# A change to a kernel

A Trainium2 kernel in Tile for eight cores. Each change is traced through the code before it is run; then its result is given, and at the end why.

## The inputs

From the reference program:

~~~python
kernel_name = 'mk_decoder_preln_d1_seqx_r4_97a4d4'
~~~

The reference program's inputs, by name, type and shape, before any split over the cores:

~~~text
x: bfloat16 [1, 2048, 256]
ctx_768: bfloat16 [1, 1601, 192]
L0_attn_wavelengths: bfloat16 [128]
L0_attn_phase_bias: bfloat16 [128]
L0_attn_Wq: bfloat16 [128, 256]
L0_attn_bq: bfloat16 [128]
L0_attn_Wk: bfloat16 [128, 256]
L0_attn_bk: bfloat16 [128]
L0_attn_Wv: bfloat16 [128, 256]
L0_attn_bv: bfloat16 [128]
L0_attn_Wo: bfloat16 [256, 128]
L0_attn_bo: bfloat16 [256]
L0_xattn_Wq: bfloat16 [256, 256]
L0_xattn_bq: bfloat16 [256]
L0_xattn_Wk: bfloat16 [192, 256]
L0_xattn_bk: bfloat16 [256]
L0_xattn_Wv: bfloat16 [192, 256]
L0_xattn_bv: bfloat16 [256]
L0_xattn_W1: bfloat16 [256, 512]
L0_xattn_b1: bfloat16 [512]
L0_xattn_W2: bfloat16 [512, 256]
L0_xattn_b2: bfloat16 [256]
L0_ffn_W1: bfloat16 [8, 256, 1024]
L0_ffn_b1: bfloat16 [8, 1024]
L0_ffn_W2: bfloat16 [8, 1024, 256]
L0_ffn_b2: bfloat16 [8, 256]
L0_ffn_Wr: bfloat16 [256, 8]
L0_ffn_br: bfloat16 [8]
~~~

## The kernel

This version passes the check below.

~~~python
import math
import numpy as np
import ml_dtypes
import concourse.bass as bass
from concourse import mybir
BF = mybir.dt.bfloat16
F16 = mybir.dt.float16
F32 = mybir.dt.float32
ALU = mybir.AluOpType
ACT = mybir.ActivationFunctionType
AX = mybir.AxisListType
N_CORES = 8
SEQ = 2048
TOK = SEQ // N_CORES
D = 256
M_CTX = 1601
KT = 13
LAST = M_CTX - 12 * 128
HEADS = 16
E = 8
F = 1024
CAP = 64
MAGIC = 12582912.0
TWO_PI = 6.283185
EPS = 1e-5
def input_shard_spec():
    return {"x": (None, ("core_a", "core_b", "hbm"), None)}
def _consts():
    p = np.arange(128)
    ident = np.eye(128)
    tri = (p[:, None] < p[None, :]).astype(np.float32)
    ones = np.ones((128, 128))
    base = np.zeros((128, 8))
    base[0] = np.arange(8) * 256
    b = np.concatenate([ident, tri, ones, base], axis=1).astype(ml_dtypes.bfloat16)
    f = np.zeros((128, 32), np.float32)
    f[:, 0:8] = (p[:, None] // 16 == np.arange(8)[None, :])
    f[:, 8:16] = 8 - np.arange(8)
    s = np.arange(512)
    iota = np.tile(np.concatenate([s // CAP * 256 + s % CAP, np.arange(CAP)]), (128, 1)).astype(np.float16)
    return b, f, iota
def kernel(tc, ins, outs):
    nc = tc.nc
    out = outs[0]
    cb, cf, ci = _consts()
    cb_d = nc.inline_tensor(cb, name="const_bf")
    cf_d = nc.inline_tensor(cf, name="const_f")
    ci_d = nc.inline_tensor(ci, name="const_i")
    ET = mybir.EngineType
    from contextlib import ExitStack, contextmanager
    with ExitStack() as ctx:
        sb = ctx.enter_context(tc.tile_pool(name="sb", bufs=1))
        wk = ctx.enter_context(tc.tile_pool(name="wk", bufs=3))
        ps = ctx.enter_context(tc.tile_pool(name="ps", bufs=2, space=bass.MemoryType.PSUM))
        ctx.enter_context(tc.manual_schedule(engines={ET.PE, ET.Activation, ET.DVE, ET.SP}))
        bank = {}
        @contextmanager
        def banks(name, shape, bufs):
            with tc.tile_pool(name=name, bufs=bufs, space=bass.MemoryType.PSUM, reuse_waits="tile") as p:
                bank["pool"], bank["n"], bank["name"] = p, shape, name
                yield
        def hb(dt=F32):
            n = bank["n"]
            return bank["pool"].tile([128, n if dt == F32 else 2 * n], dt, tag="h", name=bank["name"])
        def pa(dt=F32):
            return ps.tile([128, 512 if dt == F32 else 1024], dt, tag="pa", name="pa", bufs=1)
        def pb(dt=F32):
            return ps.tile([128, 512 if dt == F32 else 1024], dt, tag="pb", name="pb", bufs=1)
        def mm(out, lhsT, rhs, start, stop):
            nc.tensor.matmul(out, lhsT=lhsT, rhs=rhs, start=start, stop=stop, skip_group_check=True)
        tr = nc.tensor.transpose
        V = nc.vector
        A = nc.scalar
        PL = nc.gpsimd
        sy, sa, pl = nc.sync, nc.scalar, nc.gpsimd
        def T(shape, name, dt=BF):
            return sb.tile(shape, dt, name=name)
        def load(eng, name, shape, src, dt=BF):
            t = T(shape, name, dt)
            eng.dma_start(out=t[:], in_=src)
            return t
        def col(ap):
            return ap.rearrange("(p o) -> p o", o=1)
        def row(ap):
            return ap.rearrange("(o d) -> o d", o=1)
        def kp(ap, p=128):
            return ap.rearrange("(t p) d -> p t d", p=p)
        x_bf = load(sy, "x_bf", [128, 2, D], kp(ins["x"][0]))
        wqkv = T([128, 3, D], "wqkv")
        cb0 = load(sa, "cb0", [128, 392], cb_d[:, :])
        ident, tri, ones, base = cb0[:, 0:128], cb0[:, 128:256], cb0[:, 256:384], cb0[:, 384:392]
        sa.dma_start(out=wqkv[:, 1, :], in_=ins["L0_attn_Wk"][:, :])
        pl.dma_start(out=wqkv[:, 2, :], in_=ins["L0_attn_Wv"][:, :])
        pl.dma_start(out=wqkv[:, 0, :], in_=ins["L0_attn_Wq"][:, :])
        vec = T([128, 5], "vec")
        for i, k in enumerate(("wavelengths", "phase_bias", "bk", "bq", "bv")):
            (sy if i < 3 else pl).dma_start(out=vec[:, i:i + 1], in_=col(ins["L0_attn_" + k]))
        A.preload_act_table_set("natural_log_exp_and_others")
        rows = T([1, 3, D], "rows")
        ctx_bf = T([128, KT, 192], "ctx_bf")
        cx = ins["ctx_768"][0]
        cxm = cx[0:1536].rearrange("(p t) d -> p t d", p=128)
        sy.dma_start(out=ctx_bf[:, 0:4, :], in_=cxm[:, 0:4])
        sy.dma_start(out=ctx_bf[:, 4:12, :], in_=cxm[:, 4:12])
        wkx = load(sy, "wkx", [96, 2, D], kp(ins["L0_xattn_Wk"], 96))
        sy.dma_start(out=ctx_bf[0:LAST, 12, :], in_=cx[1536:M_CTX])
        wo = load(sy, "wo", [128, 2, 128], kp(ins["L0_attn_Wo"]))
        wvx = load(sy, "wvx", [96, 2, D], kp(ins["L0_xattn_Wv"], 96))
        wqx = load(sy, "wqx", [128, 2, D], kp(ins["L0_xattn_Wq"]))
        cft = load(sy, "cft", [128, 32], cf_d[:, :], F32)
        vx = T([128, 8], "vx")
        pl.dma_start(out=rows[:, 1, :], in_=row(ins["L0_attn_bo"]))
        pl.dma_start(out=vx[:, 0:2], in_=ins["L0_xattn_bq"].rearrange("(t p) -> p t", p=128))
        wz = T([128, 512], "wz")
        V.memset(wz[:], 0.0)
        cc_ = T([128, 2], "cc_", F32)
        V.memset(cc_[:, 0:1], EPS)
        V.memset(cc_[:, 1:2], TWO_PI / 4)
        onesr = T([1, 128], "onesr")
        V.memset(onesr[:], 1.0)
        vxa = T([128, KT, HEADS, 17], "vxa")
        PL.memset(vxa[:, :, :, 16:17], 1.0)
        def warm(n, t=None, w=512):
            t = t or hb()
            for i in range(n):
                mm(t[:, 0:w], wz[:, 0:128], wz[:, 0:w], True, True)
        def stats(src):
            st = wk.tile([128, 6], F32, name="st")
            mv = wk.tile([128, 2], F32, name="mv")
            V.bn_stats(out=st[:], in_=src)
            V.bn_aggr(out=mv[:], in_=st[:])
            return mv
        def rstd_ln(mv):
            rs = wk.tile([128, 2], F32, name="rs")
            A.activation(out=rs[:, 0:1], in_=mv[:, 1:2], func=ACT.Ln, bias=cc_[:, 0:1])
            return rs
        def rstd(mv, rs=None):
            rs = rs or rstd_ln(mv)
            A.activation(out=rs[:, 1:2], in_=rs[:, 0:1], func=ACT.Exp, scale=-0.5)
            return rs
        def normalize(dst, src, mv, rs):
            V.tensor_scalar(out=dst, in0=src, scalar1=mv[:, 0:1], scalar2=rs[:, 1:2], op0=ALU.subtract, op1=ALU.mult)
        def tr2(dst, src):
            for k in range(2):
                tr(dst[:, k * 128:(k + 1) * 128], src[:, k * 128:(k + 1) * 128], ident)
        head = ExitStack()
        head.enter_context(banks("hd", 512, 6))
        wT = T([128, 3, 2, 128], "wT")
        xln = T([128, 2, D], "xln")
        xT = T([128, 2, 2, 128], "xT")
        warm(6)
        def w_tr(i):
            pw = hb(BF)
            for k in range(2):
                tr(pw[:, k * 128:(k + 1) * 128], wqkv[:, i, k * 128:(k + 1) * 128], ident)
            A.copy(out=wT[:, i].rearrange("p k h -> p (k h)"), in_=pw[:, 0:256])
        mv0 = stats(x_bf[:, 0, :])
        rs0 = rstd(mv0)
        mv1 = stats(x_bf[:, 1, :])
        rs1 = rstd(mv1)
        w_tr(1)
        A.preload_act_table_set("trig_and_small")
        normalize(xln[:, 0, :], x_bf[:, 0, :], mv0, rs0)
        normalize(xln[:, 1, :], x_bf[:, 1, :], mv1, rs1)
        av = T([128, 6], "av", F32)
        V.tensor_scalar(out=av[:, 4:5], in0=vec[:, 0:1], scalar1=1e-8, scalar2=2 * math.pi, op0=ALU.add, op1=ALU.mult)
        V.reciprocal(av[:, 0:1], av[:, 4:5])
        warm(2)
        for t in range(2):
            pt = hb(BF)
            tr2(pt, xln[:, t, :])
            V.tensor_copy(xT[:, t].rearrange("p k c -> p (k c)"), pt[:, 0:256])
        V.tensor_scalar(out=av[:, 1:2], in0=vec[:, 1:2], scalar1=1 / (2 * math.pi), scalar2=None, op0=ALU.mult)
        for i in range(2):
            V.scalar_tensor_tensor(out=av[:, 2 + i:3 + i], in0=vec[:, 2 + i:3 + i], scalar=av[:, 0:1], in1=av[:, 1:2], op0=ALU.mult, op1=ALU.add)
        w_tr(2)
        w_tr(0)
        wt = pb()
        warm(1, wt, 256)
        pK, pV, pQ = hb(), pa(), pb()
        for k in range(2):
            mm(pK[:, 0:256], wT[:, 1, k, :], xT[:, :, k, :], k == 0, k == 1)
        warm(1, wt, 256)
        for t in range(2):
            for k in range(2):
                mm(pV[:, t * 128:(t + 1) * 128], xT[:, t, k, :], wT[:, 2, k, :], k == 0, k == 1)
        for k in range(2):
            mm(pQ[:, 0:256], wT[:, 0, k, :], xT[:, :, k, :], k == 0, k == 1)
        exk = [T([128, 2, 128], "exk%d" % f) for f in range(2)]
        exv = T([128, 2, 128], "exv")
        qf = [T([128, 2, 128], "qf%d" % f) for f in range(2)]
        def features(p_, off, dst):
            u = wk.tile([128, 256], F32, name="u", bufs=2)
            kk = wk.tile([128, 256], F32, name="kk", bufs=2)
            ab = wk.tile([128, 256], F32, name="ab", bufs=2)
            V.tensor_scalar(out=u[:], in0=p_[:, 0:256], scalar1=av[:, 0:1], scalar2=off, op0=ALU.mult, op1=ALU.add)
            V.tensor_scalar(out=kk[:], in0=u[:], scalar1=MAGIC, scalar2=MAGIC, op0=ALU.add, op1=ALU.subtract)
            V.tensor_tensor(out=u[:], in0=u[:], in1=kk[:], op=ALU.subtract)
            V.scalar_tensor_tensor(out=ab[:], in0=u[:], scalar=-1.0, in1=u[:], op0=ALU.mult, op1=ALU.max)
            A.activation(out=dst[1][:].rearrange("p t c -> p (t c)"), in_=u[:], func=ACT.Sin, scale=TWO_PI)
            A.activation(out=dst[0][:].rearrange("p t c -> p (t c)"), in_=ab[:], func=ACT.Sin, scale=-TWO_PI, bias=cc_[:, 1:2])
        ctxT_ = T([128, 2, KT * 128], "ctxT")
        ctxT = ctxT_[0:96]
        ctxF = ctxT_[:].rearrange("p k c -> p (k c)")
        kTx = T([128, 2, KT * 128], "kTx")
        def ctx_tr_tail():
            px = hb(BF)
            for k in range(2):
                tr(px[0:96, k * 128:k * 128 + LAST], ctx_bf[0:LAST, 12, k * 96:(k + 1) * 96], ident[0:LAST, 0:LAST])
            V.tensor_copy(ctxT[:, :, 1536:M_CTX], px[0:96, 0:256].rearrange("p (k c) -> p k c", k=2)[:, :, 0:LAST])
        def ctx_k(c, g, eng, pk=None):
            pk = pk or hb()
            for k in range(2):
                mm(pk[:], wkx[:, k, g * 128:(g + 1) * 128], ctxT[:, k, c * 512:(c + 1) * 512], k == 0, k == 1)
            eng(out=kTx[:, g, c * 512:(c + 1) * 512], in_=pk[:])
        def ctx_k_tail(pk):
            for g in range(2):
                for k in range(2):
                    mm(pk[:, g * 128:g * 128 + LAST], wkx[:, k, g * 128:(g + 1) * 128], ctxT[:, k, 1536:M_CTX], k == 0, k == 1)
            V.tensor_copy(kTx[:, :, 1536:M_CTX], pk[:, 0:256].rearrange("p (k c) -> p k c", k=2)[:, :, 0:LAST])
        def ctx_v(t0, n, p_, eng):
            for i in range(n):
                for k in range(2):
                    mm(p_[:, i * 256:(i + 1) * 256], ctxT[:, k, (t0 + i) * 128:(t0 + i + 1) * 128], wvx[:, k, :], k == 0, k == 1)
            eng(out=vxa[:, t0:t0 + n, :, 0:16], in_=p_[:, 0:n * 256].rearrange("p (t h d) -> p t h d", t=n, h=HEADS))
        def ctx_v_tail(p_):
            for k in range(2):
                mm(p_[0:LAST, 0:256], ctxT[:, k, 1536:M_CTX], wvx[:, k, :], k == 0, k == 1)
            V.tensor_copy(vxa[0:LAST, 12, :, 0:16], p_[0:LAST, 0:256].rearrange("p (h d) -> p h d", h=HEADS))
        features(pK, av[:, 2:3], exk)
        A.copy(out=exv[:].rearrange("p t c -> p (t c)"), in_=pV[:, 0:256])
        woT = T([128, D], "woT")
        xb = T([128, 2, D], "xb", F32)
        bos = T([128, D], "bos", F32)
        vxf = T([128, 8], "vxf", F32)
        def ctx_tr_mm(c):
            px = hb(BF)
            for k in range(2):
                for t in range(4):
                    tr(px[0:96, k * 512 + t * 128:k * 512 + (t + 1) * 128], ctx_bf[:, c * 4 + t, k * 96:(k + 1) * 96], ident)
            return px
        pxs = [ctx_tr_mm(c) for c in range(3)]
        pwo = hb(BF)
        for t in range(2):
            tr(pwo[:, t * 128:(t + 1) * 128], wo[:, t, :], ident)
        A.copy(out=woT[:], in_=pwo[:, 0:256])
        warm(3, hb())
        features(pQ, av[:, 3:4], qf)
        A.preload_act_table_set("natural_log_exp_and_others")
        for c in range(3):
            V.tensor_copy(ctxT[:, :, c * 512:(c + 1) * 512], pxs[c][0:96, :].rearrange("p (k c) -> p k c", k=2))
        pbo = pa()
        mm(pbo[:, 0:256], vec[:, 4:5].to_broadcast([128, 128]), woT[:], True, False)
        mm(pbo[:, 0:256], onesr[:], rows[:, 1, :], False, True)
        A.copy(out=bos[:], in_=pbo[:, 0:256])
        ctx_tr_tail()
        wt = pb()
        warm(1, wt)
        evk = [T([128, 8, 256], "evk%d" % f) for f in range(2)]
        evv = T([128, 8, 256], "evv")
        w1x = T([128, 2, 512], "w1x")
        with tc.collective(replica_groups=[list(range(8))], shared_outs=[evk[0][:], evk[1][:], evv[:]], sems=3) as cc:
            pieces = [(evk[1], exk[1]), (evk[0], exk[0]), (evv, exv)]
            incs = [cc.remote_dma_broadcast_einops(d[:], s_[:].rearrange("p t c -> p (t c)"), remote_sem=cc.sems[i], repeat="R p f -> S p R f") for i, (d, s_) in enumerate(pieces)]
            for i, (d, s_) in enumerate(pieces):
                cc.wait_inc(cc.sems[i], incs[i], acquire=[d[:]])
        PL.tensor_copy(vxf[:, 0:2], vx[:, 0:2])
        for t in range(2):
            PL.tensor_tensor(out=xb[:, t, :], in0=x_bf[:, t, :], in1=bos[:], op=ALU.add)
        PL.tensor_copy(w1x[0:1, 0, 0:1], evv[0:1, 0, 0:1])
        sy.dma_start(out=w1x[:], in_=kp(ins["L0_xattn_W1"]))
        w2x = load(sy, "w2x", [128, 4, D], kp(ins["L0_xattn_W2"]))
        sy.dma_start(out=vx[:, 2:4], in_=ins["L0_xattn_bv"].rearrange("(t p) -> p t", p=128))
        sy.dma_start(out=vx[:, 4:8], in_=ins["L0_xattn_b1"].rearrange("(t p) -> p t", p=128))
        sy.dma_start(out=rows[:, 2, :], in_=row(ins["L0_xattn_b2"]))
        cit = load(sy, "cit", [128, 576], ci_d[:, :], F16)
        wr = load(sy, "wr", [128, 2, E], ins["L0_ffn_Wr"].rearrange("(t p) e -> p t e", p=128))
        brz = T([128, E], "brz")
        b2z = T([128, D], "b2z")
        ohT = T([128, 2, 128], "ohT")
        PL.memset(brz[:], 0.0)
        PL.memset(b2z[:], 0.0)
        PL.memset(ohT[:], 0.0)
        sy.dma_start(out=brz[0:1, :], in_=row(ins["L0_ffn_br"]))
        sy.dma_start(out=b2z[0:8, :], in_=ins["L0_ffn_b2"][:, :])
        b1r = load(sy, "b1r", [8, F], ins["L0_ffn_b1"][:, :])
        w1m = T([128, E, 2, F], "w1m")
        w2m = T([128, E, 8, D], "w2m")
        for e in range(0, E, 2):
            sy.dma_start(out=w1m[:, e:e + 2], in_=ins["L0_ffn_W1"][e:e + 2].rearrange("e (k p) f -> p e k f", p=128))
            sy.dma_start(out=w2m[:, e:e + 2], in_=ins["L0_ffn_W2"][e:e + 2].rearrange("e (j p) d -> p e j d", p=128))
        PT = T([128, 2, 16, 128], "PT")
        sums = T([128, 2, 17], "sums", F32)
        x1 = T([128, 2, D], "x1", F32)
        x1n = T([128, 2, D], "x1n")
        x1T = T([128, 2, 256], "x1T")
        qm = [T([128, 4, 4, 128], "qm0"), ctx_bf[:].rearrange("p t d -> p (t d)")[:, 0:2048].rearrange("p (a b c) -> p a b c", a=4, b=4)]
        def s1_dot(s, q, u0, n, f, start, stop):
            for j in range(n):
                r, hf = (u0 + j) // 2, (u0 + j) % 2
                mm(s[:, j * 128:(j + 1) * 128], evk[f][:, r, hf * 128:(hf + 1) * 128], qf[f][:, q, :], start and j == 0, stop and j == n - 1)
        def s1_scores(q, u0, n, s=None):
            if s is None:
                s = hb()
                s1_dot(s, q, u0, n, 1, True, False)
            s1_dot(s, q, u0, n, 0, False, True)
            A.activation(out=PT[:, q, u0:u0 + n, :].rearrange("p a b -> p (a b)"), in_=s[:, 0:n * 128], func=ACT.Exp, scale=1 / math.sqrt(128))
        def s1_pv(q, pO, u0, n):
            for kt in range(u0, u0 + n):
                r, hf = kt // 2, kt % 2
                mm(pO[:, 0:128], evv[:, r, hf * 128:(hf + 1) * 128], PT[:, q, kt, :], kt == 0, kt == 15)
                mm(pO[:, 128:129], PT[:, q, kt, :], ones[:, 0:1], False, kt == 15)
        oT = T([128, 2, 128], "oT")
        rsum = T([128, 2], "rsum", F32)
        def s1_out(q, pO, py, between=()):
            V.tensor_copy(oT[:, q, :], pO[:, 0:128])
            V.tensor_copy(sums[:, q, 0:1], pO[:, 128:129])
            V.reciprocal(rsum[:, q:q + 1], sums[:, q, 0:1])
            mm(py[:, 0:256], oT[:, q, :], woT[:], True, True)
            for fn in between:
                fn()
            V.scalar_tensor_tensor(out=x1[:, q, :], in0=py[:, 0:256], scalar=rsum[:, q:q + 1], in1=xb[:, q, :], op0=ALU.mult, op1=ALU.add)
            return stats(x1[:, q, :])
        def s1_norm(q, mv, rs):
            normalize(x1n[:, q, :], x1[:, q, :], mv, rs)
        def s1_tr(q, pt):
            tr2(pt, x1n[:, q, :])
            V.tensor_copy(x1T[:, q, :], pt[:, 0:256])
        def s1_q(q, pq0, pq1):
            for g, pq in enumerate((pq0, pq1)):
                for k in range(2):
                    mm(pq[:, 0:128], wqx[:, k, g * 128:(g + 1) * 128], x1T[:, q, k * 128:(k + 1) * 128], k == 0, k == 1)
            return pq0, pq1
        def s1_mask(q, hq, pq):
            g, m0 = hq // 2, (hq % 2) * 4
            V.scalar_tensor_tensor(out=qm[q][:, hq], in0=pq[:, 0:128].unsqueeze(1).to_broadcast([128, 4, 128]), scalar=vxf[:, g:g + 1],
                                   in1=cft[:, m0:m0 + 4].unsqueeze(2).to_broadcast([128, 4, 128]), op0=ALU.add, op1=ALU.mult)
        sA = [hb() for u in range(4)]
        for u in range(4):
            s1_dot(sA[u], 0, 4 * u, 4, 1, True, False)
        s1_scores(0, 0, 4, sA[0])
        s1_scores(0, 4, 4, sA[1])
        ctx_k(0, 0, V.tensor_copy)
        s1_scores(0, 8, 4, sA[2])
        s1_scores(0, 12, 4, sA[3])
        ctx_k(0, 1, V.tensor_copy)
        pOA = pa()
        s1_pv(0, pOA, 0, 4)
        s1_scores(1, 0, 4)
        s1_pv(0, pOA, 4, 4)
        s1_scores(1, 4, 4)
        s1_pv(0, pOA, 8, 4)
        s1_scores(1, 8, 4)
        s1_pv(0, pOA, 12, 4)
        mvA = s1_out(0, pOA, pb(), [lambda: ctx_v(0, 2, hb(), A.copy)])
        s1_norm(0, mvA, rstd(mvA))
        ctx_k(1, 0, A.copy)
        s1_scores(1, 12, 4)
        ctx_k(1, 1, A.copy)
        ctx_k(2, 0, A.copy)
        s1_tr(0, pa(BF))
        pq = s1_q(0, pb(), pa())
        for hq in range(4):
            s1_mask(0, hq, pq[hq // 2])
        head.close()
        xa = ExitStack()
        xa.enter_context(banks("sc", 1536, 2))
        Pg = [T([128, 2, 1536], "Pg%d" % i) for i in range(2)]
        O = T([128, 2, D], "O")
        OT = T([128, 2, 256], "OT")
        hx = T([128, 2, 4, 128], "hx")
        x2 = T([128, 2, D], "x2", F32)
        x2n = T([128, 2, D], "x2n")
        x2T = T([128, 2, 256], "x2T")
        b1x = T([128, 4], "b1x", F32)
        b1T = T([128, 8, E], "b1T", F32)
        x1b = T([128, 2, D], "x1b", F32)
        b2s = T([128, D], "b2s", F32)
        units = [(0, u) for u in ([(0, 0)], [(0, 1), (1, 0)], [(1, 1), (2, 0), (2, 1)], [(0, 2), (1, 2), (2, 2)], [(0, 3), (1, 3), (2, 3)])]
        for q, k0 in ((0, 3), (1, 0)):
            quads = [(kt, hq) for kt in range(k0, KT - 1) for hq in range(4)]
            units += [(q, quads[o:o + 3]) for o in range(0, len(quads), 3)]
            units += [(q, [(KT - 1, hq) for hq in range(3)]), (q, [(KT - 1, 3)])]
        n_a = len([u for u in units if u[0] == 0])
        Ps = {}
        acc = {}
        def scores(i):
            q, unit = units[i]
            s = hb()
            m = 128 if unit[0][0] < 12 else LAST
            for j, (kt, hq) in enumerate(unit):
                mm(s[0:m, j * 512:(j + 1) * 512], kTx[:, hq // 2, kt * 128:kt * 128 + m], qm[q][:, hq], True, True)
            P = Pg[i % 2][:, i // 2 % 2, :]
            n = len(unit) * 512
            A.activation(out=P[0:m, 0:n], in_=s[0:m, 0:n], func=ACT.Exp, scale=0.25)
            Ps[i] = P
        def pv(i):
            q, unit = units[i]
            P = Ps.pop(i)
            if q not in acc:
                acc[q] = pa()
            m = 128 if unit[0][0] < 12 else LAST
            for j, (kt, hq) in enumerate(unit):
                for hh in range(4):
                    h = hq * 4 + hh
                    c = j * 512 + hh * 128
                    mm(acc[q][:, h * 17:h * 17 + 17], P[0:m, c:c + 128], vxa[0:m, kt, h, :], kt == 0 and h == 0, kt == KT - 1 and h == HEADS - 1)
            if i + 1 == len(units) or units[i + 1][0] != q:
                x_norm(q)
        def x_norm(q):
            a_ = acc[q][:, 0:272].rearrange("p (h c) -> p h c", h=HEADS)
            rc = wk.tile([128, HEADS, 1], F32, name="rc")
            V.reciprocal(rc[:], a_[:, :, 16:17])
            V.tensor_tensor(out=O[:, q, :].rearrange("p (h c) -> p h c", h=HEADS), in0=a_[:, :, 0:16],
                            in1=rc[:].to_broadcast([128, HEADS, 16]), op=ALU.mult)
            V.tensor_copy(sums[:, q, 1:17], a_[:, :, 16])
        def tr_copy(q, dst, src, fast):
            if fast:
                p0, p1 = hb(BF), hb(BF)
                tr(p0[:, 0:128], src[:, q, 0:128], ident)
                tr(p1[:, 0:128], src[:, q, 128:256], ident)
                A.copy(out=dst[:, q, 0:128], in_=p0[:, 0:128])
                V.tensor_copy(dst[:, q, 128:256], p1[:, 0:128])
            else:
                pt = pb(BF)
                tr2(pt, src[:, q, :])
                V.tensor_copy(dst[:, q, :], pt[:, 0:256])
        def f_tr(q, fast):
            tr_copy(q, OT, O, fast)
        def f_1(q, fast):
            ph = [hb(), hb()] if fast else [pb()]
            for f in range(4):
                p_ = ph[f % len(ph)]
                for k in range(2):
                    mm(p_[:, f * 128:(f + 1) * 128], w1x[:, k, f * 128:(f + 1) * 128], OT[:, q, k * 128:(k + 1) * 128], k == 0, k == 1)
            for f in range(4):
                p_ = ph[f % len(ph)]
                if fast and f % 2 == 0:
                    A.activation(out=hx[:, q, f, :], in_=p_[:, f * 128:(f + 1) * 128], func=ACT.Relu, bias=b1x[:, f:f + 1])
                else:
                    V.tensor_scalar(out=hx[:, q, f, :], in0=p_[:, f * 128:(f + 1) * 128], scalar1=b1x[:, f:f + 1], scalar2=0.0, op0=ALU.add, op1=ALU.max)
        def f_2(q, fast):
            py = pb()
            for f in range(4):
                mm(py[:, 0:256], hx[:, q, f, :], w2x[:, f, :], f == 0, f == 3)
            V.tensor_tensor(out=x2[:, q, :], in0=py[:, 0:256], in1=x1b[:, q, :], op=ALU.add)
            return stats(x2[:, q, :])
        def f_2n(q, mv, rs):
            normalize(x2n[:, q, :], x2[:, q, :], mv, rs)
        def f_3(q, fast):
            tr_copy(q, x2T, x2n, fast)
        nmx = T([128, 2, 1], "nmx", F32)
        c2 = T([128, 2, E], "c2", F32)
        m2 = T([128, 2], "m2", F32)
        oh = T([128, 2, E], "oh")
        ee = T([128, 2, E], "ee", F32)
        gsum = T([128, 2], "gsum", F32)
        gate = T([128, 2], "gate", F32)
        slot = T([128, 2], "slot", F32)
        cum = T([128, 2, E], "cum", F32)
        Dm = T([128, 2, 640], "Dm")
        DT = ctxF[:, 1280:2560].rearrange("p (s q c) -> p s q c", s=5, q=2)
        def f_4(q, fast):
            lg = pb()
            for k in range(2):
                mm(lg[:, 0:8], x2T[:, q, k * 128:(k + 1) * 128], wr[:, k, :], k == 0, False)
            mm(lg[:, 0:8], ones, brz[:], False, True)
            V.tensor_reduce(out=nmx[:, q, 0:1], in_=lg[:, 0:8], axis=AX.X, op=ALU.max)
            V.scalar_tensor_tensor(out=c2[:, q, :], in0=lg[:, 0:8], scalar=nmx[:, q, 0:1], in1=cft[:, 8:16], op0=ALU.is_ge, op1=ALU.mult)
            V.tensor_reduce(out=m2[:, q:q + 1], in_=c2[:, q, :], axis=AX.X, op=ALU.max)
            V.tensor_scalar(out=oh[:, q, :], in0=c2[:, q, :], scalar1=m2[:, q:q + 1], scalar2=None, op0=ALU.is_equal)
            V.tensor_scalar(out=ee[:, q, :], in0=lg[:, 0:8], scalar1=nmx[:, q, 0:1], scalar2=None, op0=ALU.subtract)
        def f_4e(q):
            A.activation(out=ee[:, q, :], in_=ee[:, q, :], func=ACT.Exp)
        def f_5(q, pc):
            mm(pc[:, 0:8], tri, oh[:, q, :], True, False)
            if q:
                mm(pc[:, 0:8], ones, oh[:, 0, :], False, False)
            mm(pc[:, 0:8], ones, base, False, True)
            V.tensor_tensor(out=cum[:, q, :], in0=pc[:, 0:8], in1=oh[:, q, :], op=ALU.mult)
            V.tensor_reduce(out=slot[:, q:q + 1], in_=cum[:, q, :], axis=AX.X, op=ALU.add)
            V.tensor_scalar(out=Dm[:, q, 0:512], in0=cit[:, 0:512], scalar1=slot[:, q:q + 1], scalar2=None, op0=ALU.is_equal)
        def f_6(q):
            V.tensor_reduce(out=gsum[:, q:q + 1], in_=ee[:, q, :], axis=AX.X, op=ALU.add)
            V.reciprocal(gate[:, q:q + 1], gsum[:, q:q + 1])
        def f_dt(q, pt):
            for s4 in range(4):
                tr(pt[:, s4 * 128:(s4 + 1) * 128], Dm[:, q, s4 * 128:(s4 + 1) * 128], ident)
            tr(pt[0:8, 512:640], oh[:, q, :], ident)
            V.tensor_copy(DT[:, 0:4, q, :], pt[:, 0:512].rearrange("p (s c) -> p s c", s=4))
            V.tensor_copy(ohT[0:8, q, :], pt[0:8, 512:640])
        def bias_prep():
            p_ = pb()
            mm(p_[:, 0:256], onesr[:], rows[:, 2, :], True, True)
            V.tensor_copy(b2s[:], p_[:, 0:256])
            for q in range(2):
                PL.tensor_tensor(out=x1b[:, q, :], in0=x1[:, q, :], in1=b2s[:], op=ALU.add)
        def bias_prep2():
            p_ = pb()
            for f in range(4):
                for k in range(2):
                    mm(p_[:, f:f + 1], w1x[:, k, f * 128:(f + 1) * 128], vx[:, 2 + k:3 + k], k == 0, k == 1)
            V.tensor_tensor(out=b1x[:], in0=p_[:, 0:4], in1=vx[:, 4:8], op=ALU.add)
        def bias_prep3():
            p_ = pb(BF)
            for j in range(8):
                tr(p_[:, j * 8:(j + 1) * 8], b1r[0:8, j * 128:(j + 1) * 128], ident[0:8, 0:8])
            V.tensor_copy(b1T[:].rearrange("p j e -> p (j e)"), p_[:, 0:64])
        hooks = {}
        def hook(i, fn):
            hooks.setdefault(i, []).append(fn)
        box = {}
        def b_pv():
            box["pO"] = pb()
            s1_pv(1, box["pO"], 0, 8)
        def b_pv2():
            s1_pv(1, box["pO"], 8, 8)
        def b_q():
            p_ = pb()
            pq = s1_q(1, p_, p_[:, 128:256])
            for hq in range(4):
                s1_mask(1, hq, pq[hq // 2])
        def b_out():
            box["mv"] = s1_out(1, box["pO"], pb())
        def b_ln():
            box["rs"] = rstd_ln(box["mv"])
        def b_norm():
            s1_norm(1, box["mv"], rstd(box["mv"], box["rs"]))
        hook(0, b_pv)
        hook(1, b_pv2)
        hook(2, b_out)
        hook(3, b_ln)
        hook(4, b_norm)
        hook(6, lambda: s1_tr(1, pb(BF)))
        for i, t in ((3, 2), (4, 3), (5, 4), (7, 5), (9, 6), (11, 7), (12, 8), (13, 9), (14, 10), (15, 11)):
            hook(i, lambda t=t: ctx_v(t, 1, pb(), V.tensor_copy))
        hook(8, lambda: ctx_k(2, 1, V.tensor_copy, pb()))
        hook(10, lambda: ctx_k_tail(pb()))
        hook(16, b_q)
        hook(18, lambda: ctx_v_tail(pb()))
        hook(n_a, bias_prep)
        hook(n_a + 1, bias_prep2)
        hook(n_a + 2, bias_prep3)
        b0 = n_a + 2
        hook(b0 + 1, lambda: f_tr(0, False))
        hook(b0 + 2, lambda: f_1(0, False))
        def a_2():
            box["mv2"] = f_2(0, False)
        def a_ln():
            box["rs2"] = rstd_ln(box["mv2"])
        hook(b0 + 4, a_2)
        hook(b0 + 5, a_ln)
        hook(b0 + 6, lambda: f_2n(0, box["mv2"], rstd(box["mv2"], box["rs2"])))
        hook(b0 + 7, lambda: f_3(0, False))
        hook(b0 + 8, lambda: f_4(0, False))
        hook(b0 + 9, lambda: f_4e(0))
        hook(b0 + 10, lambda: f_5(0, pb()))
        hook(b0 + 11, lambda: f_6(0))
        hook(b0 + 12, lambda: f_dt(0, pb(BF)))
        n_u = len(units)
        for i in range(n_u):
            scores(i)
            if i >= 2:
                pv(i - 2)
            for fn in hooks.pop(i, []):
                fn()
        pv(n_u - 2)
        pv(n_u - 1)
        assert not hooks, hooks
        xa.close()
        ctx.enter_context(banks("tl", 512, 6))
        xd = ctxF[:, 0:1280].rearrange("p (k c) -> p k c", k=2)
        f_tr(1, True)
        wt = pb()
        warm(1, wt)
        f_1(1, True)
        pd = [hb(), hb()]
        for k in range(2):
            mm(pd[k][:], x2n[:, 0, k * 128:(k + 1) * 128], Dm[:, 0, 0:512], True, False)
        wt = pa()
        mv = f_2(1, True)
        f_2n(1, mv, rstd(mv))
        warm(6, wt)
        f_3(1, True)
        warm(1, wt)
        f_4(1, True)
        f_4e(1)
        A.preload_act_table_set("gelu_and_others")
        warm(3, wt)
        pc = pa()
        f_5(1, pc)
        mm(pc[:, 16:24], ones, oh[:, 0, :], False, False)
        mm(pc[:, 16:24], ones, oh[:, 1, :], False, True)
        for k in range(2):
            mm(pd[k][:], x2n[:, 1, k * 128:(k + 1) * 128], Dm[:, 1, 0:512], False, True)
        for c in range(2):
            A.copy(out=xd[:, 0, c * 256:(c + 1) * 256], in_=pd[0][:, c * 256:(c + 1) * 256])
            V.tensor_copy(xd[:, 1, c * 256:(c + 1) * 256], pd[1][:, c * 256:(c + 1) * 256])
        key = T([128, 8], "key", F32)
        top = T([128, 8], "top", F32)
        tix = T([128, 8], "tix", mybir.dt.uint32)
        ovb = T([128, 2], "ovb", F32)
        ohr = T([128, 2, E], "ohr", F32)
        b1o = T([128, 2, 8], "b1o", F32)
        bt = T([128, 8, E], "bt", F32)
        def overflow_slots():
            V.tensor_scalar(out=ovb[:], in0=tix[:, 0:2], scalar1=256.0, scalar2=64.0, op0=ALU.mult, op1=ALU.add)
            for q in range(2):
                V.tensor_scalar(out=Dm[:, q, 512:640].rearrange("p (o c) -> p o c", o=2), in0=cit[:, 512:576].unsqueeze(1).to_broadcast([128, 2, 64]),
                                scalar1=ovb[:, 0:1], scalar2=slot[:, q:q + 1], op0=ALU.add, op1=ALU.is_equal)
        def overflow_bias():
            V.tensor_scalar(out=ohr[:, 0, :], in0=key[:], scalar1=top[:, 0:1], scalar2=None, op0=ALU.is_equal)
            V.tensor_tensor(out=bt[:], in0=b1T[:], in1=ohr[:, 0, :].unsqueeze(1).to_broadcast([128, 8, E]), op=ALU.mult)
            V.tensor_reduce(out=b1o[:, 0, :], in_=bt[:], axis=AX.X, op=ALU.add)
        ysb = T([128, 5, D], "ysb")
        hms = {}
        def layer1(b, w=None, bias=None):
            p1 = hb()
            w = w or (lambda k, j: w1m[:, b, k, j * 128:(j + 1) * 128])
            bias = b1T[:, :, b] if bias is None else bias
            for j in range(8):
                for k in range(2):
                    mm(p1[:, j * 64:(j + 1) * 64], w(k, j), xd[:, k, b * 64:(b + 1) * 64], k == 0, k == 1)
            hp = wk.tile([128, 8, CAP], F32, name="hp", bufs=2)
            V.tensor_tensor(out=hp[:], in0=p1[:].rearrange("p (j c) -> p j c", j=8), in1=bias.unsqueeze(2).to_broadcast([128, 8, CAP]), op=ALU.add)
            hm = wk.tile([128, 8, CAP], BF, name="hm", bufs=5)
            A.activation(out=hm[:].rearrange("p a b -> p (a b)"), in_=hp[:].rearrange("p a b -> p (a b)"), func=ACT.Gelu)
            hms[b] = hm
        def layer2(b):
            p2 = hb()
            for j in range(8):
                for o in range(2):
                    nc.tensor.matmul(p2[o * 64:o * 64 + 64, 0:256], lhsT=hms[b + o][:, j, :], rhs=w2m[:, b + o, j, :], start=j == 0, stop=j == 7,
                                     skip_group_check=True, tile_position=(0, o * 64))
            A.copy(out=ysb[:, b // 2, :], in_=p2[:, 0:256])
        def layer2_overflow():
            p2 = hb()
            for j in range(4):
                for o in range(2):
                    nc.tensor.matmul(p2[o * 64:o * 64 + 64, 0:256], lhsT=hms[8][:, o * 4 + j, :], rhs=w2o[:, o * 4 + j, :], start=j == 0, stop=j == 3,
                                     skip_group_check=True, tile_position=(0, o * 64))
            A.copy(out=ysb[:, 4, :], in_=p2[:, 0:256])
        def combine(s4, last=False):
            for q in range(2):
                mm(po[q][:, 0:256], DT[:, s4, q, :], ysb[:, s4, :], False, last)
        V.scalar_tensor_tensor(out=key[:], in0=pc[:, 16:24], scalar=8.0, in1=cft[:, 8:16], op0=ALU.mult, op1=ALU.add)
        V.max(out=top[:], in_=key[:])
        V.max_index(out=tix[:], in_max=top[:], in_values=key[:])
        w1o = T([128, 2, F], "w1o")
        w2o = T([128, 8, D], "w2o")
        eo = nc.values_load(tix[0:1, 0:1], engines=[ET.SP], min_val=0, max_val=7)
        sy.dma_start(out=w1o[:], in_=ins["L0_ffn_W1"][bass.ds(eo, 1)].rearrange("e (k p) f -> p (e k) f", p=128))
        sy.dma_start(out=w2o[:], in_=ins["L0_ffn_W2"][bass.ds(eo, 1)].rearrange("e (j p) d -> p (e j) d", p=128))
        layer1(0)
        layer1(1)
        lim = T([128, 2, 2, 17], "lim", F32)
        okn = T([128, 4], "okn", F32)
        okb = T([128, 1], "okb")
        flag = T([128, 1], "flag", mybir.dt.int32)
        V.tensor_scalar(out=lim[:, 0], in0=sums[:], scalar1=1e-20, scalar2=None, op0=ALU.is_ge)
        V.scalar_tensor_tensor(out=lim[:, 1], in0=sums[:], scalar=1e20, in1=lim[:, 0], op0=ALU.is_le, op1=ALU.mult)
        V.tensor_reduce(out=okn[:, 3:4], in_=lim[:, 1], axis=AX.XY, op=ALU.add)
        V.tensor_copy(okb[:], okn[:, 3:4])
        mm(pc[:, 32:33], ones, okb[:], False, True)
        V.tensor_scalar(out=okn[:, 0:1], in0=pc[:, 32:33], scalar1=4352.0, scalar2=None, op0=ALU.is_ge)
        V.scalar_tensor_tensor(out=okn[:, 1:2], in0=top[:, 0:1], scalar=8.0 * 128 + 8, in1=okn[:, 0:1], op0=ALU.is_le, op1=ALU.mult)
        V.scalar_tensor_tensor(out=okn[:, 2:3], in0=top[:, 1:2], scalar=8.0 * 64 + 8, in1=okn[:, 1:2], op0=ALU.is_le, op1=ALU.mult)
        V.tensor_scalar(out=flag[:], in0=okn[:, 2:3], scalar1=0.5, scalar2=None, op0=ALU.is_lt)
        ptd = hb(BF)
        f_dt(1, ptd)
        overflow_slots()
        layer1(2)
        layer1(3)
        po = [pa(), pb()]
        for q in range(2):
            mm(po[q][:, 0:256], ohT[:, q, :], b2z[:], True, False)
        layer2(0)
        pov = hb()
        for k in range(2):
            for q in range(2):
                mm(pov[:, k * 64:(k + 1) * 64], x2n[:, q, k * 128:(k + 1) * 128], Dm[:, q, 512:576], q == 0, q == 1)
        A.copy(out=xd[:, :, 512:576], in_=pov[:, 0:128].rearrange("p (k c) -> p k c", k=2))
        layer1(4)
        layer1(5)
        overflow_bias()
        layer2(2)
        combine(0)
        ptd = hb(BF)
        for q in range(2):
            tr(ptd[:, q * 128:(q + 1) * 128], Dm[:, q, 512:640], ident)
        V.tensor_copy(DT[:, 4, :, :], ptd[:, 0:256].rearrange("p (q c) -> p q c", q=2))
        layer1(6)
        layer1(7)
        f_6(1)
        layer2(4)
        combine(1)
        layer1(8, w=lambda k, j: w1o[:, k, j * 128:(j + 1) * 128], bias=b1o[:, 0, :])
        layer2(6)
        combine(2)
        layer2_overflow()
        combine(3)
        combine(4, True)
        fin = T([128, 2, D], "fin")
        allo = [Pg[t][:].rearrange("p a c -> p (a c)")[:, 0:2048].rearrange("p (r c) -> p r c", r=8) for t in range(2)]
        for q in range(2):
            V.scalar_tensor_tensor(out=fin[:, q, :], in0=po[q][:, 0:256], scalar=gate[:, q:q + 1], in1=x2[:, q, :], op0=ALU.mult, op1=ALU.add)
        def softmax_rows(parts, scale, width):
            mx = wk.tile([128, 5], F32, name="mx")
            for i, (s_, n) in enumerate(parts):
                V.tensor_reduce(out=mx[:, i:i + 1], in_=s_[:, 0:n], axis=AX.X, op=ALU.max)
            V.tensor_reduce(out=mx[:, 4:5], in_=mx[:, 0:len(parts)], axis=AX.X, op=ALU.max)
            V.tensor_scalar(out=mx[:, 4:5], in0=mx[:, 4:5], scalar1=-scale, scalar2=None, op0=ALU.mult)
            Pr = PT[:, 0].rearrange("p a b -> p (a b)")
            o = 0
            for s_, n in parts:
                A.activation(out=Pr[:, o:o + n], in_=s_[:, 0:n], func=ACT.Exp, scale=scale, bias=mx[:, 4:5])
                o += n
            for k0 in range(0, width, 1024):
                pt = pb(BF)
                n = min(1024, width - k0)
                for k in range(k0, k0 + n, 128):
                    m = min(128, width - k)
                    tr(pt[0:m, k - k0:k - k0 + 128], Pr[:, k:k + m], ident)
                full = n // 128 * 128
                if full:
                    V.tensor_copy(PT[:, 1, k0 // 128:(k0 + full) // 128, :], pt[:, 0:full].rearrange("p (a b) -> p a b", b=128))
                if full < n:
                    V.tensor_copy(PT[0:n - full, 1, (k0 + full) // 128, :], pt[0:n - full, full:full + 128])
        def slow_path():
            A.preload_act_table_set("natural_log_exp_and_others")
            for q in range(2):
                parts = []
                for b in range(4):
                    s_ = hb()
                    for j in range(2):
                        for f in (1, 0):
                            mm(s_[:, j * 256:(j + 1) * 256], qf[f][:, q, :], evk[f][:, 2 * b + j, :], f == 1 and j == 0, f == 0)
                    parts.append((s_, 512))
                softmax_rows(parts, 1 / math.sqrt(128), 2048)
                pO = pa()
                for kt in range(16):
                    mm(pO[:, 0:128], evv[:, kt // 2, (kt % 2) * 128:(kt % 2) * 128 + 128], PT[:, 1, kt, :], kt == 0, kt == 15)
                    mm(pO[:, 128:129], PT[:, 1, kt, :], ones[:, 0:1], False, kt == 15)
                mv = s1_out(q, pO, pb())
                s1_norm(q, mv, rstd(mv))
                s1_tr(q, pa(BF))
                pq = s1_q(q, pb(), pa())
                for hq in range(4):
                    s1_mask(q, hq, pq[hq // 2])
                PL.tensor_tensor(out=x1b[:, q, :], in0=x1[:, q, :], in1=b2s[:], op=ALU.add)
                for h in range(HEADS):
                    parts = []
                    for c in range(0, M_CTX, 512):
                        n = min(512, M_CTX - c)
                        s_ = hb()
                        mm(s_[:, 0:n], qm[q][:, h // 4, h % 4, :], kTx[:, h // 8, c:c + n], True, True)
                        parts.append((s_, n))
                    softmax_rows(parts, 0.25, M_CTX)
                    a_ = pa()
                    for kt in range(KT):
                        m = 128 if kt < 12 else LAST
                        mm(a_[:, 0:17], PT[0:m, 1, kt, :], vxa[0:m, kt, h, :], kt == 0, kt == KT - 1)
                    rc = wk.tile([128, 1], F32, name="rc1")
                    V.reciprocal(rc[:], a_[:, 16:17])
                    V.tensor_scalar(out=O[:, q, h * 16:(h + 1) * 16], in0=a_[:, 0:16], scalar1=rc[:], scalar2=None, op0=ALU.mult)
                f_tr(q, False)
                f_1(q, False)
                mv = f_2(q, False)
                f_2n(q, mv, rstd(mv))
                f_3(q, False)
                f_4(q, False)
                f_4e(q)
                f_6(q)
                f_5(q, pb())
            A.preload_act_table_set("gelu_and_others")
            po = [pa(), pb()]
            rank = wk.tile([128, 2], F32, name="rank", bufs=1)
            for p in range(4):
                V.tensor_scalar(out=rank[:], in0=slot[:], scalar1=-64.0 * p, scalar2=None, op0=ALU.add)
                for q in range(2):
                    V.tensor_scalar(out=Dm[:, q, 0:512], in0=cit[:, 0:512], scalar1=rank[:, q:q + 1], scalar2=None, op0=ALU.is_equal)
                    f_dt(q, hb(BF))
                    if p == 0:
                        mm(po[q][:, 0:256], ohT[:, q, :], b2z[:], True, False)
                for k in range(2):
                    pd = hb()
                    for q in range(2):
                        mm(pd[:], x2n[:, q, k * 128:(k + 1) * 128], Dm[:, q, 0:512], q == 0, q == 1)
                    V.tensor_copy(xd[:, k, 0:512], pd[:])
                for b in range(0, E, 2):
                    layer1(b)
                    layer1(b + 1)
                    layer2(b)
                    for q in range(2):
                        mm(po[q][:, 0:256], DT[:, b // 2, q, :], ysb[:, b // 2, :], False, p == 3 and b == 6)
            for q in range(2):
                V.scalar_tensor_tensor(out=fin[:, q, :], in0=po[q][:, 0:256], scalar=gate[:, q:q + 1], in1=x2[:, q, :], op0=ALU.mult, op1=ALU.add)
        slow = nc.values_load(flag[0:1, 0:1], min_val=0, max_val=1)
        with tc.collective(replica_groups=[list(range(8))], shared_outs=allo, sems=2) as cc:
            send = lambda: [cc.remote_dma_broadcast_einops(allo[t], fin[:, t, :], remote_sem=cc.sems[t], repeat="R p f -> S p R f") for t in range(2)]
            with tc.If(slow > 0) as branch:
                slow_path()
                send()
            with branch.Else():
                incs = send()
            for t in range(2):
                cc.wait_inc(cc.sems[t], incs[t], acquire=[allo[t]])
        ov = out[0].rearrange("(r t p) d -> p t r d", r=8, p=128)
        for t in range(2):
            sy.dma_start(out=ov[:, t], in_=allo[t])
~~~

## The check

Each version is built for the chip and then run in the instruction-level simulator with its race detector on. The run must end, and the outputs must be finite and agree with the reference within bounds. A version can fail by a data race, a semaphore race, a deadlock, NaN or inf, wrong values, a read of memory that it has not written, or a refusal by the build. The simulator fills memory that was never written with NaN and refuses most reads of bytes that still belong to an earlier tile. Tile gives a tile its slot at its first write; tiles of one tag take their slots in the order in which the code first writes them, while other ready work may be reordered; a deadlock over slots is found when the kernel is built. The race detector takes semaphore waits and drains, with what follows from them, as order. Queue order serves between TensorE's matmuls and transposes, except in the row-tile case below; on another engine it does not order a compute instruction's write after an earlier compute instruction's read, whatever the distance. It also counts as data races, when nothing orders them, two engines on one PSUM bank and 32-partition quadrant, reads included; two matmuls from different row tiles of one tiling mode into one bank and quadrant; and two Pool instructions in which different Q7 cores both read or both write the same 16 partitions, the cores being counted from each operand's start partition. A wait on an engine's compute instruction covers its earlier compute instructions. Most reads of SBUF or PSUM bytes last written under another tensor's name are refused, padding included.

## Change 1, to the kernel above

~~~diff
--- before.py
+++ after.py
@@ -579,6 +579,14 @@
             mm(pd[k][:], x2n[:, 0, k * 128:(k + 1) * 128], Dm[:, 0, 0:512], True, False)
         wt = pa()
         mv = f_2(1, True)
+        lim = T([128, 2, 2, 17], "lim", F32)
+        okn = T([128, 4], "okn", F32)
+        okb = T([128, 1], "okb")
+        flag = T([128, 1], "flag", mybir.dt.int32)
+        V.tensor_scalar(out=lim[:, 0], in0=sums[:], scalar1=1e-20, scalar2=None, op0=ALU.is_ge)
+        V.scalar_tensor_tensor(out=lim[:, 1], in0=sums[:], scalar=1e20, in1=lim[:, 0], op0=ALU.is_le, op1=ALU.mult)
+        V.tensor_reduce(out=okn[:, 3:4], in_=lim[:, 1], axis=AX.XY, op=ALU.add)
+        V.tensor_copy(okb[:], okn[:, 3:4])
         f_2n(1, mv, rstd(mv))
         warm(6, wt)
         f_3(1, True)
@@ -591,6 +599,7 @@
         f_5(1, pc)
         mm(pc[:, 16:24], ones, oh[:, 0, :], False, False)
         mm(pc[:, 16:24], ones, oh[:, 1, :], False, True)
+        mm(pc[:, 32:33], ones, okb[:], False, True)
         for k in range(2):
             mm(pd[k][:], x2n[:, 1, k * 128:(k + 1) * 128], Dm[:, 1, 0:512], False, True)
         for c in range(2):
@@ -646,6 +655,7 @@
         V.scalar_tensor_tensor(out=key[:], in0=pc[:, 16:24], scalar=8.0, in1=cft[:, 8:16], op0=ALU.mult, op1=ALU.add)
         V.max(out=top[:], in_=key[:])
         V.max_index(out=tix[:], in_max=top[:], in_values=key[:])
+        V.tensor_scalar(out=okn[:, 0:1], in0=pc[:, 32:33], scalar1=4352.0, scalar2=None, op0=ALU.is_ge)
         w1o = T([128, 2, F], "w1o")
         w2o = T([128, 8, D], "w2o")
         eo = nc.values_load(tix[0:1, 0:1], engines=[ET.SP], min_val=0, max_val=7)
@@ -653,19 +663,6 @@
         sy.dma_start(out=w2o[:], in_=ins["L0_ffn_W2"][bass.ds(eo, 1)].rearrange("e (j p) d -> p (e j) d", p=128))
         layer1(0)
         layer1(1)
-        lim = T([128, 2, 2, 17], "lim", F32)
-        okn = T([128, 4], "okn", F32)
-        okb = T([128, 1], "okb")
-        flag = T([128, 1], "flag", mybir.dt.int32)
-        V.tensor_scalar(out=lim[:, 0], in0=sums[:], scalar1=1e-20, scalar2=None, op0=ALU.is_ge)
-        V.scalar_tensor_tensor(out=lim[:, 1], in0=sums[:], scalar=1e20, in1=lim[:, 0], op0=ALU.is_le, op1=ALU.mult)
-        V.tensor_reduce(out=okn[:, 3:4], in_=lim[:, 1], axis=AX.XY, op=ALU.add)
-        V.tensor_copy(okb[:], okn[:, 3:4])
-        mm(pc[:, 32:33], ones, okb[:], False, True)
-        V.tensor_scalar(out=okn[:, 0:1], in0=pc[:, 32:33], scalar1=4352.0, scalar2=None, op0=ALU.is_ge)
-        V.scalar_tensor_tensor(out=okn[:, 1:2], in0=top[:, 0:1], scalar=8.0 * 128 + 8, in1=okn[:, 0:1], op0=ALU.is_le, op1=ALU.mult)
-        V.scalar_tensor_tensor(out=okn[:, 2:3], in0=top[:, 1:2], scalar=8.0 * 64 + 8, in1=okn[:, 1:2], op0=ALU.is_le, op1=ALU.mult)
-        V.tensor_scalar(out=flag[:], in0=okn[:, 2:3], scalar1=0.5, scalar2=None, op0=ALU.is_lt)
         ptd = hb(BF)
         f_dt(1, ptd)
         overflow_slots()
@@ -683,6 +680,9 @@
         layer1(4)
         layer1(5)
         overflow_bias()
+        V.scalar_tensor_tensor(out=okn[:, 1:2], in0=top[:, 0:1], scalar=8.0 * 128 + 8, in1=okn[:, 0:1], op0=ALU.is_le, op1=ALU.mult)
+        V.scalar_tensor_tensor(out=okn[:, 2:3], in0=top[:, 1:2], scalar=8.0 * 64 + 8, in1=okn[:, 1:2], op0=ALU.is_le, op1=ALU.mult)
+        V.tensor_scalar(out=flag[:], in0=okn[:, 2:3], scalar1=0.5, scalar2=None, op0=ALU.is_lt)
         layer2(2)
         combine(0)
         ptd = hb(BF)
@@ -802,6 +802,7 @@
                 slow_path()
                 send()
             with branch.Else():
+                cc.rebase()
                 incs = send()
             for t in range(2):
                 cc.wait_inc(cc.sems[t], incs[t], acquire=[allo[t]])
~~~

### Trace

1. The diff, hunk by hunk.
- Hunk 1: `lim`, `okn`, `okb`, `flag` and four VectorE ops from `sums` move up, between `f_2(1, True)` and `f_2n`. All are SBUF, pool `sb`.
- Hunk 2: `mm(pc[:, 32:33], ones, okb[:], False, True)` moves to just after the two `pc[:, 16:24]` matmuls, in the PSUM bank of tag `pa`.
- Hunk 3: the `pc[:, 32:33]` read into `okn[:, 0:1]` moves to just after `V.max_index`.
- Hunk 4: the old block leaves its place after `layer1(1)`.
- Hunk 5: the two `top` comparisons and the `flag` write go after `overflow_bias()`.
- Hunk 6: `cc.rebase()` is added at the head of the Else branch, on the collective with `sems=2`.

2. Is every byte of `sums` written before the earlier read? `sums` is [128, 2, 17]. Column 0 comes from `s1_out(0, ...)` in the head and `s1_out(1, ...)` in `b_out`, hook 2. Columns 1:17 come from `V.tensor_copy(sums[:, q, 1:17], a_[:, :, 16])` in `x_norm`. `x_norm(0)` runs at the last q=0 unit, and `x_norm(1)` inside `pv(n_u - 1)`, which precedes `xa.close()`. All 34 columns are therefore written, under the name `sums`, ahead of the new place; Tile adds the VectorE read-after-write waits.

3. Neighbours on VectorE: before is `stats` in `f_2`, after is `normalize` in `f_2n`. `mv` is held in `wk` with three buffers and no new `wk` tile is made between. The moved ops wait for nothing on PE, so they only delay `normalize`. Tile sizes are unchanged, each is a tag of its own with one tile, and space does not grow.

4. Does the earlier matmul find its operand and the right bits? `okb` is written by `V.tensor_copy(okb[:], okn[:, 3:4])` long before it in code order, which gives a PE wait on VectorE. In the bank, `f_5(1, pc)` begins with `mm(pc[:, 0:8], tri, oh[:, q, :], True, False)`. The Trainium skill's PSUM page says such a start clears the bits of the whole 2 KiB bank over the written quadrants; the output is 128 partitions, so all four. The later matmuls set only columns 0:8 and 16:24. Column 32 is still clear, so the moved matmul overwrites: 128 rows of 34 give 4352, and 34 is exact in bf16. The threshold is met with equality by `is_ge`.

5. Bank conflict? VectorE reads `pc[:, 0:8]` in `f_5`, and PE then writes 16:24 and 32:33. They share the tile, and Tile serializes two engines on one bank within a tensor. Next, VectorE reads 16:24 for `key` and 32:33 for `okn[:, 0:1]`, both after the matmuls through that dependency. The old matmul after the `key` read is gone, so one PE-after-VectorE wait goes with it, needed by nothing else. PE's next writer of the `pa` slot is `po[0]`, first written at the `ohT` matmul; it waits for the release of `pc`, whose last reader is now the hunk 3 read.

6. Can the in-order queues close a cycle? PE at the moved matmul needs `okb`, queued on VectorE before `f_2n`, while PE's own `f_3(1)` needs `f_2n`: the same direction. VectorE at `okn[:, 0:1]` needs a PE matmul ahead of the second `pd` pair, which needs `Dm[:, 1]` from `f_5`. That is also earlier on VectorE. No cycle.

7. `wt = pa()` precedes the moved lines, but its first write is `warm(6, wt)` and `pc` follows it. The tag order is unchanged.

8. Late flag: `okn[:, 1:2]` reads `top` and `okn[:, 0:1]`; `top` is written once by `V.max`. `flag` is complete before `nc.values_load(flag[0:1, 0:1], ...)`, far below. The column order 0, 1, 2 is kept.

9. `cc.rebase()`: could it break the counts? `incs` is still taken from Else's `send()`, and the waits follow the branches. Either branch sends two broadcasts, so each semaphore sees the same arrivals whichever branch each core takes. The body of `rebase` is not printed, and the Trainium skill does not say what it does. The name and place suggest restarting the collective's bookkeeping for the alternative branch; nothing printed shows a harm.

10. Weighing: the moved arithmetic is sound. The riskiest access is the `pc[:, 32:33]` matmul, closed by the `True` start in `f_5` and the wait on `okb`. The residue is the unseen `rebase`. The forecast is a pass.

Verdict before the run: it passes the check (chance of passing: 80 in 100).

### Result

The version passed the check.

## Why change 1 passed

A near version deadlocked:

~~~text
concourse.bass_interp.DeadlockException: Deadlock detected!
Tile pa_1567 (needed by I-1569, InstMatmult from kernel.py::70) is waiting for a slot of tag 'pa' (without tag= or offset=, a tile's tag is its name) of pool 'ps' (bufs=1); all of that tag's slots are held by pa_1431.
If the tiles on a line above must be live at the same time, raise bufs= for their tag or give some of them another tag.
Core 0, ins I-1570, InstMatmult from kernel.py::70 deadlocked waiting for instruction I-1569, InstMatmult from kernel.py::70 to start in instruction I-1570
[cut]
~~~

From that version to this one:

~~~diff
--- before.py
+++ after.py
@@ -656,4 +656,5 @@
         V.max(out=top[:], in_=key[:])
         V.max_index(out=tix[:], in_max=top[:], in_values=key[:])
+        V.tensor_scalar(out=okn[:, 0:1], in0=pc[:, 32:33], scalar1=4352.0, scalar2=None, op0=ALU.is_ge)
         w1o = T([128, 2, F], "w1o")
         w2o = T([128, 8, D], "w2o")
@@ -680,5 +681,4 @@
         layer1(5)
         overflow_bias()
-        V.tensor_scalar(out=okn[:, 0:1], in0=pc[:, 32:33], scalar1=4352.0, scalar2=None, op0=ALU.is_ge)
         V.scalar_tensor_tensor(out=okn[:, 1:2], in0=top[:, 0:1], scalar=8.0 * 128 + 8, in1=okn[:, 0:1], op0=ALU.is_le, op1=ALU.mult)
         V.scalar_tensor_tensor(out=okn[:, 2:3], in0=top[:, 1:2], scalar=8.0 * 64 + 8, in1=okn[:, 1:2], op0=ALU.is_le, op1=ALU.mult)
~~~

The place that could most easily break is the single slot of tag `pa` (`bufs=1`), which `pc` occupies. The next tile of that tag is `po[0]`, made by `po = [pa(), pb()]` and first written by `mm(po[q][:, 0:256], ohT[:, q, :], b2z[:], True, False)`. That write needs every reader of `pc` to have gone before it.

In this version the last reader, `V.tensor_scalar(out=okn[:, 0:1], in0=pc[:, 32:33], ...)`, stands right after `V.max_index`, ahead of the `po` matmuls, so `pc` can be released.

The near version kept that read after `overflow_bias()`, which the code issues after the `po` matmuls, `layer2(0)`, `layer1(4)` and `layer1(5)`. PE, scheduled in the order written, stops at the first `po` matmul; `layer1(4)` on PE cannot start behind it; VectorE's bias add in `layer1(4)` needs that PE result and stands before the late `pc` read. The slot is never freed. The message names tag `pa`, `bufs=1` and holder `pa_1431`, with I-1570 waiting for I-1569; `pa_1431` is likely `pc` and `pa_1567` likely `po[0]`. The rule, from the message and the code's one-slot tag under `tc.manual_schedule`: the old tile's last reader must be reachable before the new tile's first write.

The two remaining `okn` operations and `flag` touch SBUF only and may stay late.

The trace in hindsight. The forecast was right. Step 5 decided it: it named `po[0]` as the next tile of the `pa` slot and the moved `okn[:, 0:1]` read as the last reader of `pc`. It did not spell out that this read is queued ahead of the `po` matmul, and step 6 checked cycles only up to `okn[:, 0:1]`, without the slot. Step 10 ranked the `pc[:, 32:33]` matmul as riskiest, not the slot. The count 128 × 34 = 4352 holds. Step 3's "no new `wk` tile is made between" overlooks the `wk` tile `rs`, which `rstd(mv)` makes between `stats` and `normalize`; `rs` has another tag than `mv`, so nothing follows from it. Step 9 rested on the unprinted body of `cc.rebase()`; the pass settles that it does no harm in the simulator here, nothing about the chip.

To carry over. When reads of a PSUM tile from a one-slot tag are moved in a manually scheduled kernel, check that its last reader still stands before the first write of the next tile of that tag, and needs nothing queued behind that write.
